# A change to a kernel

A Trainium2 kernel in raw Bass. Each change is traced through the code before it is run; then its result is given, and at the end why.

## The inputs

From the reference program:

~~~python
kernel_name = 'mk_conv_seq_d1_conv_nhwc192_r2_188ace'
~~~

The reference program's inputs, by name, type and shape:

~~~text
x: float32 [8, 64, 64, 96]
L0_conv_u_w: float32 [288, 96]
L0_conv_u_b: float32 [288]
L0_conv_v_w: float32 [288, 96]
L0_conv_v_b: float32 [288]
L0_conv_o_w: float32 [96, 288]
L0_conv_o_b: float32 [96]
L0_conv_rpe1_pos_w: float32 [256, 1]
L0_conv_rpe1_pos_b: float32 [256]
L0_conv_rpe1_lw: float32 [3, 256, 256]
L0_conv_rpe1_lb: float32 [3, 256]
L0_conv_rpe1_out_w: float32 [288, 256]
L0_conv_rpe1_out_b: float32 [288]
L0_conv_rpe2_pos_w: float32 [256, 1]
L0_conv_rpe2_pos_b: float32 [256]
L0_conv_rpe2_lw: float32 [3, 256, 256]
L0_conv_rpe2_lb: float32 [3, 256]
L0_conv_rpe2_out_w: float32 [288, 256]
L0_conv_rpe2_out_b: float32 [288]
~~~

## The kernel

This version passes the check below. Parts that the changes do not touch are left out, as marked.

~~~python
import itertools
import concourse.bass as bass
from concourse import mybir
from contextlib import ExitStack
IMAGES, HEIGHT, WIDTH, E = 8, 64, 64, 96
D = 288
RPE, LAYERS = 256, 3
EPS = 1e-8
P = 128
H = P // 2
NB = 4
STEPS = HEIGHT // 2
HALVES = IMAGES // NB
ALL_STEPS = HALVES * STEPS
KE = E + 1
NCH = D // E
UNIT = 8
UNITS = D // UNIT
RC = RPE // P
TOK = NB * P
# ... lines 21 to 29 stand in the diff
    f32, f32r, i32 = mybir.dt.float32, mybir.dt.float32r, mybir.dt.int32
    ALU, ACT, AX = mybir.AluOpType, mybir.ActivationFunctionType, mybir.AxisListType
    ctx = ExitStack()
    with ctx:
        base = -(-nc.sbuf_base // 32) * 32
        def place(name, shape, offset, dtype=f32):
            return nc.alloc_sbuf_tensor_at(name, shape, dtype, offset=base + offset)
        V_BYTES = STEPS * D * NB * 4
# ... lines 38 to 43 left out
        r_ob = place("r_ob", [1, 2, D], R0 + 16896)
        V = V_BYTES
        U_BYTES = D * NB * 4
        u_in = place("u_in", [P, CH, NB, D], V)
        x_e = place("x_e", [E, 2, TOK], V + 18432)
        x_e1 = place("x_e1", [E, CH, TOK], V + 18432)
# ... lines 50 to 89 stand in the diff
            return ctx.enter_context(nc.semaphore(name))
        x_all_loaded = sem("x_all_loaded")
        weights_loaded, wo_loaded, wo_split = sem("weights_loaded"), sem("wo_loaded"), sem("wo_split")
        w_split = sem("w_split")
        pos_loaded, rpe_loaded = sem("pos_loaded"), sem("rpe_loaded")
        zeroed, consts_ready, positions = sem("zeroed"), sem("consts_ready"), sem("positions")
        dve_chain, norm_chain = sem("dve_chain"), sem("norm_chain")
        rpe_squared, rpe_summed, rpe_diag = sem("rpe_squared"), sem("rpe_summed"), sem("rpe_diag")
        rpe_spread, rpe_normed, rpe_layer = sem("rpe_spread"), sem("rpe_normed"), sem("rpe_layer")
        a_ready, a_stored = sem("a_ready"), sem("a_stored")
        xn_loaded, squared, norms_summed, norms_ready = (
            sem("xn_loaded"), sem("squared"), sem("norms_summed"), sem("norms_ready"))
        xa_loaded = [sem(f"xa_loaded{k}") for k in range(2)]
        x_scaled, x_transposed, xh_ready, xl_ready = (
            sem("x_scaled"), sem("x_transposed"), sem("xh_ready"), sem("xl_ready"))
        projected, silu_done = sem("projected"), sem("silu_done")
        rows_set, g_rows_set = sem("rows_set"), sem("g_rows_set")
        ua_stored = [sem(f"ua_stored{k}") for k in range(2)]
        ub_stored = sem("ub_stored")
        u_loaded = [sem(f"u_loaded{k}") for k in range(CH)]
        ug_part, ug_ready, y_transposed = sem("ug_part"), sem("ug_ready"), sem("y_transposed")
        gh_ready, gl_ready = sem("gh_ready"), sem("gl_ready")
        o_projected, o_ready = sem("o_projected"), sem("o_ready")
        xe_loaded = [[sem(f"xe_loaded{h}{k}") for k in range((2, CH)[h])] for h in range(2)]
        o_stored = [[sem(f"o_stored{h}{k}") for k in range((2, CH)[h])] for h in range(2)]
# ... lines 115 to 122 stand in the diff
            engine.wait_ge(semaphore, count)
        def chunks(engine, body, alone=1, after=None, tail=2):
            for c in range(alone):
                body(c, c == 0, False)
            if after:
                after()
            with engine.Fori(alone, CHUNKS - tail) as c:
                body(c, False, False)
# ... lines 131 to 138 stand in the diff
            def rows_of(half, step, steps, i):
                j, first = step // (STEPS // 2), STEPS * half + 2 * (step % (STEPS // 2))
                return x[first:first + 2 * steps].rearrange("s (q c) (j i e) -> j i c (s q) e", q=2, j=2, i=2)[j, i]
# ... lines 142 to 144 left out
            def load_x_all(c):
                wait(sp, x_all_loaded, 32 * c)
                for i in range(2):
                    sp.dma_start(x_all[H * i:H * i + H, CH * c:CH * (c + 1)].rearrange("p s n e -> p (s n) e"),
                                 rows_of(0, CH * c, CH, i)).then_inc(x_all_loaded, 16)
            load_x_all(0)
            sp.dma_start(r_pw[:, 0], pos_w).then_inc(pos_loaded, 16)
            sp.dma_start(r_pw[:, 1], pos_b).then_inc(pos_loaded, 16)
            sp.dma_start(w_raw[0:E, 0], v_wT).then_inc(weights_loaded, 16)
            sp.dma_start(w_raw[E:KE, 0], v_b).then_inc(weights_loaded, 16)
            sp.dma_start(w_raw[0:E, 1], u_wT).then_inc(weights_loaded, 16)
            sp.dma_start(w_raw[E:KE, 1], u_b).then_inc(weights_loaded, 16)
            load_x_all(1)
            sp.dma_start(r_lb[:], lb).then_inc(rpe_loaded, 16)
# ... lines 159 to 163 left out
            sp.dma_start(wo_raw[0:E], o_wT.rearrange("(k c) e -> c k e", c=E)).then_inc(wo_loaded, 16)
            sp.dma_start(wo_raw[E:KE, 0], o_b).then_inc(wo_loaded, 16)
            def store_a():
                sp.wait_ge(a_ready, 2)
                for n in range(2):
# ... lines 169 to 177 stand in the diff
            def load_u(half, t, r):
                sp.dma_start(u_in[:, r % CH].rearrange("p n c -> p (n c)"),
                             u_dram[half, bass.ds(t, 1)].rearrange("s p m -> p (s m)")).then_inc(u_loaded[r % CH], 16)
            def store_u(half, t, source, stored):
                sp.wait_ge(silu_done, PAIRS * (STEPS * half + t) + PAIRS)
                sp.dma_start(u_dram[half, bass.ds(t, 1)].rearrange("s p m -> p (s m)"),
                             source.rearrange("p n c -> p (n c)")).then_inc(stored, 16)
            def load_xe(half, t, r):
                k = r % (2, CH)[half]
                sp.dma_start((x_e, x_e1)[half][:, k].rearrange("e (s m) -> e s m", s=2), tokens_of(x_eT, half, t)
                             ).then_inc(xe_loaded[half][k], 16)
            def store_out(half, t, r):
                k = r % (2, CH)[half]
                sp.wait_ge(o_ready, STEPS * half + t + 1)
                sp.dma_start(tokens_of(out, half, t), (x_e, x_e1)[half][:, k].rearrange("e (s m) -> e s m", s=2)
                             ).then_inc(o_stored[half][k], 16)
# ... lines 194 to 201 stand in the diff
                    sp.dma_start(stage[k][H * i:H * i + H].rearrange("p a k c -> p a (k c)"), runs
                                 ).then_inc(stage_loaded[k], 16)
            def after_networks():
# ... lines 205 to 210 stand in the diff
                for r in range(CH):
                    store_u(0, CH * c + r, u_in[:, r % 2], ua_stored[r % 2])
            for c in range(CHUNKS):
                if c == LAYERS + 1:
# ... lines 215 to 260 stand in the diff
                def body(c, first, last):
                    for r in range(CH):
                        t = CH * c + r
                        if not (first and r == 0) and not (last and r > 0):
                            sp.wait_ge(y_transposed, NCH * t)
                            load_u(0, t + 3, r + 3)
                        if t + 3 < STEPS:
                            sp.wait_ge(x_transposed, STEPS + t + 2)
                            load_xa(t + 3, r + 1)
                        if not first or r >= 2:
                            sp.wait_ge(o_stored[0][r % 2], 32 * c + 16 * (r // 2))
# ... lines 272 to 284 stand in the diff
                    for r in range(CH):
                        t = CH * c + r
                        if not (first and r == 0) and not (last and r > 0):
                            sp.wait_ge(y_transposed, NCH * STEPS + NCH * t)
                            load_u(1, t + 3, r + 3)
                        if not (first and r < CH - 1) and not (last and r == CH - 1):
                            up = (r + 1) // CH
                            sp.wait_ge(o_stored[1][(r + 1) % CH], 16 * c + 16 * up)
# ... lines 293 to 303 left out
            for k in range(2):
                sp.wait_ge(o_stored[0][k], 16 * (STEPS // 2))
            for k in range(CH):
                sp.wait_ge(o_stored[1][k], 16 * (STEPS // CH))
        @block.gpsimd
        def _(pool):
            nc.gpsimd.memset(ident[:], 0.0).then_inc(zeroed, 1)
            nc.gpsimd.memset(r_ones[:], 1.0).then_inc(zeroed, 1)
            pool.wait_ge(zeroed, 2)
            nc.gpsimd.affine_select(out=ident[:], in_=ident[:], compare_op=ALU.not_equal, fill=1.0, base=0,
                                    pattern=[[-1, P]], channel_multiplier=1).then_inc(consts_ready, 1)
            nc.gpsimd.iota(r_posi[:], pattern=[[-1, P]], base=WIDTH - 1, channel_multiplier=0).then_inc(positions, 1)
            pool.wait_ge(positions, 1)
            nc.gpsimd.tensor_copy(r_pos[:], r_posi[:]).then_inc(positions, 1)
            def scale(xs, source, r):
                factor = rn[:, bass.ds(xs * NB, NB)].unsqueeze(2).to_broadcast([P, NB, E])
                nc.gpsimd.tensor_tensor(out=xa[r % 2][:], in0=source, in1=factor, op=ALU.mult).then_inc(x_scaled, 1)
            def scale_a0(t, c, r):
# ... lines 322 to 329 stand in the diff
                nc.gpsimd.tensor_tensor(out=target, in0=source, in1=source, op=ALU.mult).then_inc(squared, 1)
            def square_a0(c, r):
                if r == 0:
                    pool.wait_ge(x_all_loaded, 32 * (c + 1))
                    wait(pool, norms_summed, c)
                square(x_all[:, bass.ds(CH * c + r, 1)].rearrange("p s n e -> p (s n) e"),
                       x_sq[:, NB * r:NB * (r + 1)])
            def square_a1(j):
                pool.wait_ge(xn_loaded, 32 * (j + 1))
                square(x_n[:], x_n[:])
# ... lines 340 to 342 left out
                square_a0(1, r)
            def phase_a(c, first, last):
# ... lines 345 to 362 stand in the diff
                return nc.gpsimd.tensor_tensor(
                    out=tile, in0=tile, in1=v[:, bass.ds(t * NB, NB), start:end], op=ALU.mult)
            def open_b(half):
                conv_through(pool, half, EARLY // UNIT - 1)
                gate(half, 0, 0, 1, 0, EARLY).then_inc(ug_part, 1)
                conv_through(pool, half, UNITS - 1)
# ... lines 369 to 385 stand in the diff
                    if not (last and r == CH - 1):
                        gate(1, CH * c + (r + 1), r + 1, c + 1 + (r + 1) // CH).then_inc(ug_ready, 1)
            chunks(pool, body1)
        @block.scalar
        def _(act):
            def high_x(xs, r, bank=X_BANK):
                act.wait_ge(x_transposed, xs + 1)
                wait(act, projected, PAIRS * (xs - 1))
                nc.scalar.copy(xh[r % 2][0:E], ps[0:E, bank]).then_inc(xh_ready, 1)
            def silu(xs, pair, target):
                act.wait_ge(projected, PAIRS * xs + (pair + 1))
                b = 2 * (pair % 2)
                nc.scalar.activation(target, ps[:, b:b + 2, 0:D], ACT.Silu).then_inc(silu_done, 1)
# ... lines 399 to 402 left out
            def silu_u(half, t, pair, tile, stored, count):
                wait(act, stored, count)
                silu(STEPS * half + t, 2 + pair, tile[:, 2 * pair:2 * pair + 2])
            def high_g(m, k, bank, tile, free):
                act.wait_ge(y_transposed, NCH * m + (k + 1))
                wait(act, o_projected, free)
                nc.scalar.copy(tile[0:E, 0, k], ps[0:E, bank]).then_inc(gh_ready, 1)
            high_x(0, 0)
            def phase_a(c, first, last):
                for r in range(CH):
# ... lines 413 to 415 left out
                    for pair in range(2):
                        silu_v(0, t, pair)
                    for pair in range(2):
                        silu_u(0, t, pair, u_in[:, r % 2], ua_stored[r % 2], 32 * c + 16 * (r // 2))
            chunks(act, phase_a)
            def phase_c(half):
# ... lines 422 to 442 stand in the diff
                    start = first and r == 0
                    if not start and not (last and r == CH - 1):
                        high_x(STEPS + t + 1, r + 1)
                    banks = [Y_BANK + (NCH * r + k) % 2 for k in range(NCH)]
                    if start:
                        for pair in range(2):
# ... lines 449 to 469 left out
        def _(dve):
# ... lines 471 to 475 left out
            def inverse(total, root, inv):
                ts, stt = nc.vector.tensor_scalar, nc.vector.scalar_tensor_tensor
                steps = [lambda: ts(root.bitcast(i32), total.bitcast(i32), 1, None, ALU.logical_shift_right),
                         lambda: ts(root.bitcast(i32), root.bitcast(i32), float(ROOT_GUESS), None, ALU.add)]
                for _ in range(3):
                    steps += [lambda: nc.vector.reciprocal(inv, root),
                              lambda: stt(out=inv, in0=inv, scalar=0.5, in1=total, op0=ALU.mult, op1=ALU.mult),
                              lambda: stt(out=root, in0=root, scalar=0.5, in1=inv, op0=ALU.mult, op1=ALU.add)]
                return steps + [lambda: ts(root, root, EPS, None, ALU.add)]
            for k in range(2):
                nc.vector.memset(xh[k][E:KE].bitcast(f32), 1.0).then_inc(rows_set, 1)
                nc.vector.memset(xl[k][E:KE].bitcast(f32), 0.0).then_inc(rows_set, 1)
            dve.wait_ge(x_all_loaded, 32)
            for r in (2, 3):
                nc.vector.tensor_tensor(out=x_sq[:, NB * r:NB * (r + 1)], in0=x_all[:, r], in1=x_all[:, r],
                                        op=ALU.mult).then_inc(squared, 1)
            dve.wait_ge(pos_loaded, 2 * 16)
            dve.wait_ge(positions, 2)
            for n in range(2):
                for c in range(RC):
# ... lines 496 to 498 left out
            def norms(first_step, steps, batch, layer=None):
                cols = steps * NB
                wide = cols if layer is None else cols + 2
                total, root, inv = (n_tmp[:, k, 0:wide] for k in range(3))
                small = [lambda: nc.vector.tensor_scalar(total[:, 0:cols], total[:, 0:cols], 1.0 / E, None, ALU.mult)]
                small += inverse(total, root, inv)
                small += [lambda: nc.vector.reciprocal(rn[:, bass.ds(first_step * NB, cols)], root[:, 0:cols])]
                links = len(small) - 1
                def piece(k):
                    if k == 0:
                        dve.wait_ge(norms_summed, batch + 1)
                        if layer is not None:
                            dve.wait_ge(rpe_summed, layer + 1)
                            nc.vector.tensor_scalar(total[:, cols:wide], ps[:, 7, 0:2 * P:P], 1.0 / RPE, None, ALU.mult)
                    else:
                        dve.wait_ge(norm_chain, links * batch + k)
                    small[k]().then_inc(norm_chain if k < links else norms_ready, 1)
                    if k == links and layer is not None:
                        link(nc.vector.reciprocal(inv[:, cols:wide], root[:, cols:wide]))
                        for n in range(2):
                            nc.vector.tensor_scalar(r_diag[:, n], ident[:], inv[:, cols + n:cols + n + 1], None,
                                                    ALU.mult).then_inc(rpe_diag, 1)
                return [lambda k=k: piece(k) for k in range(len(small))]
            def sum_squares(steps, x2, batch, squares):
                dve.wait_ge(squared, squares)
                nc.vector.reduce_sum(n_tmp[:, 0, 0:steps * NB], x2, axis=AX.X).then_inc(norms_summed, 1)
# ... lines 525 to 535 stand in the diff
            def rpe_square():
                nc.vector.tensor_tensor(out=r_sq[:], in0=r_h[:], in1=r_h[:], op=ALU.mult).then_inc(rpe_squared, 1)
            def rpe_norm(layer):
                dve.wait_ge(rpe_spread, layer + 1)
                for c in range(RC):
# ... lines 541 to 543 left out
            def rpe_finish(layer):
# ... lines 545 to 547 left out
                for n in range(2):
                    if layer == LAYERS:
                        nc.vector.tensor_copy(r_a[:, n], ps[:, 4 + n, 0:D]).then_inc(a_ready, 1)
# ... lines 551 to 558 left out
            def low_x(xs, r, bank=X_BANK):
                dve.wait_ge(xh_ready, xs + 1)
                nc.vector.tensor_tensor(out=xl[r % 2][0:E], in0=ps[0:E, bank], in1=xh[r % 2][0:E].bitcast(f32),
                                        op=ALU.subtract).then_inc(xl_ready, 1)
# ... lines 563 to 572 left out
            def phase_a(c, first, last):
                networks = isinstance(c, int) and c <= LAYERS
                for r in range(CH):
                    if not (last and r == CH - 1):
                        low_x(CH * c + (r + 1), r + 1)
                    if r == 0 and not last:
                        pieces = norms_a0(c + 1, c if networks else None)
# ... lines 580 to 591 left out
            for n, (w, raw) in enumerate(((wo[0:E], wo_raw[0:E]), (wo[E:KE, :, 0:1], wo_raw[E:KE, 0:1]))):
                nc.vector.tensor_copy(w[:, 0], raw).then_inc(wo_split, 1)
                dve.wait_ge(wo_split, 2 * n + 1)
                nc.vector.tensor_tensor(out=w[:, 1], in0=raw, in1=w[:, 0].bitcast(f32), op=ALU.subtract).then_inc(wo_split, 1)
            def phase_c(half):
# ... lines 597 to 637 stand in the diff
            def low_g(m, k, bank, tile):
                dve.wait_ge(gh_ready, NCH * m + (k + 1))
                nc.vector.tensor_tensor(out=tile[0:E, 1, k], in0=ps[0:E, bank], in1=tile[0:E, 0, k].bitcast(f32),
                                        op=ALU.subtract).then_inc(gl_ready, 1)
            def add_x(half, t, r, loads):
                k = r % (2, CH)[half]
                tile = (x_e, x_e1)[half][:, k]
                dve.wait_ge(xe_loaded[half][k], loads)
                dve.wait_ge(o_projected, STEPS * half + t + 1)
                bank = O_BANK if half == 0 else 6 + r % 2
                nc.vector.tensor_tensor(out=tile, in0=ps[0:E, bank], in1=tile, op=ALU.add).then_inc(o_ready, 1)
            def body0(c, first, last):
                for r in range(CH):
                    t = CH * c + r
                    start = first and r == 0
# ... lines 653 to 670 stand in the diff
                for r in range(CH):
                    t = CH * c + r
                    if not first or r >= 2:
                        add_x(1, t - 2, r + 2, 16 * c + (16 if r >= 2 else 0))
                    for k in range(NCH):
                        low_g(STEPS + t, k, NCH * (r % 2) + k, g1[r % 2])
            phase_c(0)
            set_rows(0, [g])
            for tile, value in ((xh[1], 1.0), (xl[1], 0.0)):
                nc.vector.memset(tile[E:KE].bitcast(f32), value).then_inc(rows_set, 1)
            chunks(dve, body0)
            phase_c(1)
            set_rows(1, g1)
            chunks(dve, body1)
            for t in range(STEPS - 2, STEPS):
                add_x(1, t, t, 16 * CHUNKS)
        @block.tensor
        def _(pe):
# ... lines 689 to 721 left out
            def transpose_x(xs, r, bank=X_BANK):
                pe.wait_ge(x_scaled, xs + 1)
                wait(pe, xl_ready, xs)
                for n in range(NB):
                    last = nc.tensor.transpose(ps[0:E, bank, n * P:(n + 1) * P], xa[r % 2][:, n], ident[:])
                last.then_inc(x_transposed, 1)
# ... lines 728 to 744 left out
            def project_out(m, tile, bank, free, which=range(NCH)):
                for k in which:
# ... lines 747 to 749 left out
                    rows = KE if k == 0 else E
# ... lines 751 to 753 left out
                    if k == NCH - 1:
                        last.then_inc(o_projected, 1)
            pe.wait_ge(consts_ready, 1)
            transpose_x(0, 0)
            pe.wait_ge(rows_set, 4)
            pe.wait_ge(w_split, 4)
            def phase_a(c, first, last):
                for r in range(CH):
# ... lines 762 to 766 left out
                    for pair in range(PAIRS):
                        project(t, r, pair)
            chunks(pe, phase_a, LAYERS + 1)
            def phase_c(half):
                def transpose_v(n):
# ... lines 772 to 832 stand in the diff
                    xs = STEPS + t
# ... lines 834 to 843 stand in the diff
                        transpose_g(0, t, r, k, banks[k], 0 if start else NCH * t + (k - 1))
                    if not start:
                        if first and r == 1:
                            pe.wait_ge(rows_set, 6)
                        for pair in range(2):
                            project(xs, r, pair)
                    transpose_g(0, t, r, 2, banks[2], NCH * t + 1)
                    project(xs, r, 2)
                    if start:
# ... lines 853 to 904 left out
~~~

## The check

Each version is built for the chip and then run in the instruction-level simulator with its race detector on. The run must end, and the outputs must be finite and agree with the reference within bounds. A version can fail by a data race, a semaphore race, a deadlock, NaN or inf, wrong values, a read of memory that it has not written, or a refusal by the build. The simulator fills memory that was never written with NaN and refuses most reads of bytes that still belong to an earlier tile.

## Change 1, to the kernel above

~~~diff
--- before.py
+++ after.py
@@ -21,9 +21,7 @@
 CH = 4
 CHUNKS = STEPS // CH
 PAIRS = 4
-NORM_STEPS = 2
 STAGES = 3
-YSETS = 3
 EARLY = 256
 ROOT_GUESS = 0x1FBD1DF5
 def tno_kernel(nc, x, x_eT, u_wT, u_b, v_wT, v_b, o_wT, o_b, pos_w, pos_b, lwT, lb, out_wT, out_b, out):
@@ -50,40 +48,39 @@
         XHL = [22528, 28160]
         xh = [place(f"xh{k}", [KE, TOK], V + XHL[k], f32r) for k in range(2)]
         xl = [place(f"xl{k}", [KE, TOK], V + XHL[k] + 2048, f32r) for k in range(2)]
-        xa = [place(f"xa{k}", [P, NB, E], V + (26624, 32256)[k]) for k in range(2)]
-        u_out = place("u_out", [P, NB, D], V + 33792)
-        g = place("g", [KE, 2, NCH, TOK], V + 38400, f32r)
+        xa = [place(f"xa{k}", [P, NB, E], V + (26624, 49152)[k]) for k in range(2)]
+        u_out = place("u_out", [P, NB, D], V + 32256)
+        g = place("g", [KE, 2, NCH, TOK], V + 36864, f32r)
         g1 = [place(f"g1{k}", [KE, 2, NCH, TOK], V + 26624 + 12288 * k, f32r) for k in range(2)]
-        stage = [place(f"stage{k}", [P, 2, H, UNIT], V + (9216, 46592, 13824)[k]) for k in range(STAGES)]
-        toepA = [place(f"toepA{k}", [P, UNIT, H], V + (50688, 30208)[k]) for k in range(2)]
-        toepB = [place(f"toepB{k}", [P, UNIT, H], V + (28160, 32256)[k]) for k in range(2)]
-        vt = [place(f"vt{k}", [P, UNIT, P], V + 38400 + 4096 * k) for k in range(2)]
-        r_diag = place("r_diag", [P, 2, P], V + 33792)
-        r_pos = place("r_pos", [P, P], V + 34816)
-        r_ones = place("r_ones", [P, P], V + 35328)
-        r_posi = place("r_posi", [P, P], V + 35840, i32)
-        r_h = place("r_h", [P, 2, RC, P], V + 38400)
-        r_sq = place("r_sq", [P, 2, RC, P], V + 40448)
-        r_in = place("r_in", [P, 2, RC, P], V + 42496)
-        x_sq = place("x_sq", [P, CH * NB, E], V + 44544)
+        x_n = place("x_n", [P, CH * NB, E], V + 18432)
+        stage = [place(f"stage{k}", [P, 2, H, UNIT], V + U_BYTES * (2, 3, 1)[k]) for k in range(STAGES)]
+        toepA = [place(f"toepA{k}", [P, UNIT, P], V + (50688, 40960)[k]) for k in range(2)]
+        toepB = [place(f"toepB{k}", [P, UNIT, P], V + (28160, 32256)[k]) for k in range(2)]
+        vt = [place(f"vt{k}", [P, UNIT, P], V + (36864, 45056)[k]) for k in range(2)]
+        r_h = place("r_h", [P, 2, RC, P], V + 36864)
+        r_sq = place("r_sq", [P, 2, RC, P], V + 38912)
+        r_in = place("r_in", [P, 2, RC, P], V + 40960)
+        x_sq = place("x_sq", [P, CH * NB, E], V + 43008)
         r_a = place("r_a", [P, 2, D], V + 50688)
-        r_pw = place("r_pw", [P, 2, 2, RC], V + 52992)
-        r_lb = place("r_lb", [P, 2, LAYERS, RC], V + 53024)
-        K = V + 53120
+        r_diag = place("r_diag", [P, 2, P], V + 52992)
+        r_pos = place("r_pos", [P, P], V + 54016)
+        r_ones = place("r_ones", [P, P], V + 54528)
+        r_posi = place("r_posi", [P, P], V + 55040, i32)
+        wo_raw = place("wo_raw", [KE, NCH, E], V + 55552)
+        r_pw = place("r_pw", [P, 2, 2, RC], V + 32256)
+        r_lb = place("r_lb", [P, 2, LAYERS, RC], V + 32288)
+        K = V + 56704
         wv = place("wv", [KE, 2, D], K, f32r)
         wu = place("wu", [KE, 2, D], K + 2304, f32r)
         wo = place("wo", [KE, 2, NCH, E], K + 4608, f32r)
         ident = place("ident", [P, P], K + 6912)
-        swap = place("swap", [P, P], K + 7424)
-        rn = place("rn", [P, ALL_STEPS * NB], K + 7936)
-        x_n = place("x_n", [P, NORM_STEPS * NB, E], K + 8960)
-        wo_raw = place("wo_raw", [KE, NCH, E], K + 8960)
-        n_tmp = place("n_tmp", [P, 3, CH * NB + 2], K + 12032)
-        assert base + K + 12256 <= nc.sbuf_usable_end
+        rn = place("rn", [P, ALL_STEPS * NB], K + 7424)
+        n_tmp = place("n_tmp", [P, 3, CH * NB + 2], K + 8448)
+        assert base + K + 8672 <= nc.sbuf_usable_end
         ps = ctx.enter_context(nc.psum_tensor("ps", [P, 8, 512], f32))
         X_BANK, O_BANK, Y_BANK = 6, 7, 4
         VT_BANK = 4
-        SET_BANK = [0, 2, 6]
+        SET_BANK = [0, 2]
         u_dram = nc.dram_tensor("u_dram", (HALVES, STEPS, P, D * NB), f32, kind="Internal").ap()
         a_dram = nc.dram_tensor("a_dram", (2, UNITS, P, UNIT), f32, kind="Internal").ap()
         def sem(name):
@@ -115,8 +112,8 @@
         stage_loaded = [sem(f"stage_loaded{k}") for k in range(STAGES)]
         toepA_ready, toepB_ready = sem("toepA_ready"), sem("toepB_ready")
         vt_transposed, vt_ready = sem("vt_transposed"), sem("vt_ready")
-        a_done, rows_half, conv_done = sem("a_done"), sem("rows_half"), sem("conv_done")
-        y_nat, y_cross = sem("y_nat"), sem("y_cross")
+        toep_zeroed = sem("toep_zeroed")
+        columns_done, conv_done, conv_out = sem("columns_done"), sem("conv_done"), sem("conv_out")
         def wait(engine, semaphore, count):
             if isinstance(count, int) and count <= 0:
                 return
@@ -131,8 +128,7 @@
             for c in range(CHUNKS - tail, CHUNKS):
                 body(c, False, c == CHUNKS - 1)
         def conv_through(engine, half, unit):
-            engine.wait_ge(y_nat, UNITS * half + unit + 1)
-            engine.wait_ge(y_cross, 2 * (UNITS * half + unit + 1))
+            engine.wait_ge(conv_out, UNITS * half + unit + 1)
         block = ctx.enter_context(nc.Block())
         @block.sync
         def _(sp):
@@ -169,9 +165,9 @@
                     sp.dma_start(a_dram[n].rearrange("u k c -> k u c"),
                                  r_a[:, n].rearrange("p (u c) -> p u c", c=UNIT)).then_inc(a_stored, 16)
             def load_norms(j):
-                wait(sp, norms_summed, CHUNKS + j)
+                sp.wait_ge(norms_summed, CHUNKS + j)
                 for i in range(2):
-                    sp.dma_start(x_n[H * i:H * i + H], rows_of(1, NORM_STEPS * j, NORM_STEPS, i)).then_inc(xn_loaded, 16)
+                    sp.dma_start(x_n[H * i:H * i + H], rows_of(1, CH * j, CH, i)).then_inc(xn_loaded, 16)
             def load_xa(t, r):
                 for i in range(2):
                     sp.dma_start(xa[r % 2][H * i:H * i + H], rows_of(1, t, 1, i)).then_inc(xa_loaded[r % 2], 16)
@@ -194,8 +190,8 @@
             def load_stage(half, n):
                 k = n % STAGES
                 if n >= STAGES:
-                    sp.wait_ge(toepA_ready, UNITS * half + n - STAGES + 1)
-                    sp.wait_ge(toepB_ready, UNITS * half + n - STAGES + 1)
+                    sp.wait_ge(toepA_ready, 2 * (UNITS * half + n - STAGES + 1))
+                    sp.wait_ge(toepB_ready, 2 * (UNITS * half + n - STAGES + 1))
                 src = a_dram[0, n]
                 runs = bass.AP(src.tensor, src.offset, [[UNIT, H], [UNITS * P * UNIT, 2], [1, H * UNIT]])
                 for i in range(2):
@@ -205,6 +201,7 @@
                 store_a()
                 sp.wait_ge(a_stored, 32)
                 load_stage(0, 0)
+                load_stage(0, 1)
             def phase_a(c, first, last):
                 if c + 3 < CHUNKS:
                     load_x_all(c + 3)
@@ -215,46 +212,34 @@
                     after_networks()
                 phase_a(c, c == 0, c == CHUNKS - 1)
             def phase_c(half):
-                extra = {}
                 if half == 0:
-                    sp.wait_ge(norms_summed, CHUNKS)
-                    load_stage(0, 1)
-                    load_stage(0, 2)
-                    sp.wait_ge(wo_split, 4)
+                    sp.wait_ge(ua_stored[1], 16 * (STEPS // 2))
                     load_norms(0)
-                    extra[12] = lambda: load_norms(1)
-                    extra[24] = lambda: load_norms(2)
-                else:
-                    sp.wait_ge(y_transposed, NCH * STEPS)
-                    load_stage(1, 2)
-                    sp.wait_ge(o_projected, STEPS)
-                    load_stage(1, 1)
+                load_stage(half, 2)
                 for n in range(STAGES, UNITS):
                     load_stage(half, n)
-                    if n in extra:
-                        extra[n]()
-                    if n == 4:
-                        for k in range(2):
-                            if half == 0:
-                                sp.wait_ge(ua_stored[k], 16 * (STEPS // 2))
-                            else:
-                                sp.wait_ge(ub_stored, 16 * STEPS)
-                            load_u(half, k, k)
-                    if n == 6:
-                        if half:
-                            for k in range(2):
-                                sp.wait_ge(o_stored[0][k], 16 * (STEPS // 2))
+                    if half == 0 and n % 4 == 2 and n // 4 < CHUNKS:
+                        load_norms(n // 4)
+                    if n == 24:
+                        if half == 0:
+                            sp.wait_ge(ua_stored[0], 16 * (STEPS // 2))
+                            load_xa(0, 0)
+                            load_xa(1, 1)
                         else:
-                            load_xa(0, 0)
-                        for k in range((2, CH)[half]):
-                            load_xe(half, k, k)
-                sp.wait_ge(toepA_ready, UNITS * half + UNITS)
-                sp.wait_ge(toepB_ready, UNITS * half + UNITS)
-                load_u(half, 2, 2)
-                load_u(half, 3, 3)
-                if half == 0:
-                    sp.wait_ge(conv_done, 2 * UNITS)
-                    load_xa(1, 1)
+                            sp.wait_ge(ub_stored, 16 * STEPS)
+                        load_u(half, 0, 0)
+                if half:
+                    for k in range(2):
+                        sp.wait_ge(o_stored[0][k], 16 * (STEPS // 2))
+                else:
+                    sp.wait_ge(norms_summed, 2 * CHUNKS)
+                for k in range((2, CH)[half]):
+                    load_xe(half, k, k)
+                for k in (2, 3, 1):
+                    n = UNITS - STAGES + (2, 3, 1).index(k)
+                    sp.wait_ge(toepA_ready, 2 * (UNITS * half + n + 1))
+                    sp.wait_ge(toepB_ready, 2 * (UNITS * half + n + 1))
+                    load_u(half, k, k)
             def phase_b0():
                 sp.wait_ge(x_transposed, STEPS + 1)
                 load_xa(2, 2)
@@ -272,13 +257,13 @@
                             load_xe(0, t, r)
                         if not (first and r == 0):
                             store_out(0, t - 1, r + 1)
-                        if r % 2 == 0 and 2 * c + r // 2 + 3 < CHUNKS * 2:
-                            load_norms(2 * c + (r // 2 + 3))
+                        if t == STEPS - 1:
+                            for n in range(2):
+                                sp.wait_ge(y_transposed, NCH * (t + n))
+                                load_stage(1, n)
                         store_u(1, t, u_out, ub_stored)
                 for c in range(CHUNKS):
                     body(c, c == 0, c == CHUNKS - 1)
-                sp.wait_ge(y_transposed, NCH * (STEPS - 1))
-                load_stage(1, 0)
                 store_out(0, STEPS - 1, STEPS - 1)
             def phase_b1():
                 def body(c, first, last):
@@ -322,8 +307,8 @@
                 pool.wait_ge(norms_ready, c + 1)
                 wait(pool, x_transposed, t - 1)
                 scale(t, x_all[:, bass.ds(t, 1)].rearrange("p s n e -> p (s n) e"), r)
-            def scale_a1(t, loads, pair, r):
-                pool.wait_ge(norms_ready, CHUNKS + pair + 1)
+            def scale_a1(t, loads, chunk, r):
+                pool.wait_ge(norms_ready, CHUNKS + chunk + 1)
                 pool.wait_ge(xa_loaded[r % 2], 32 * loads)
                 scale(STEPS + t, xa[r % 2][:], r)
             def square(source, target):
@@ -345,18 +330,28 @@
                 for r in range(CH):
                     scale_a0(CH * c + r, c, r)
                     if first and r == 0:
-                        for k in range(2):
-                            nc.gpsimd.tensor_copy(swap[:, H * k:H * k + H], ident[:, H - H * k:P - H * k]
-                                                  ).then_inc(consts_ready, 1)
                         square_a0(1, CH - 2)
                         square_a0(1, CH - 1)
                     if not (isinstance(c, int) and c >= CHUNKS - 2):
                         for k in ((), (0,), (1,), (2, 3))[r]:
                             square_a0(c + 2, k)
             chunks(pool, phase_a)
-            for j in range(3):
+            def zero(tile, count):
+                for k in range(2):
+                    nc.gpsimd.memset(tile[H * k:H * k + H, :, H - H * k:P - H * k], 0.0).then_inc(toep_zeroed, 1)
+                    pool.wait_ge(toep_zeroed, count + k + 1)
+            pool.wait_ge(a_stored, 32)
+            zero(toepA[0], 0)
+            pool.wait_ge(norms_summed, CHUNKS)
+            pool.wait_ge(x_scaled, STEPS)
+            zero(toepA[1], 2)
+            zero(toepB[1], 4)
+            pool.wait_ge(projected, PAIRS * STEPS)
+            zero(toepB[0], 6)
+            for j in range(CHUNKS):
                 square_a1(j)
-            scale_a1(0, 1, 0, 0)
+            for t in range(2):
+                scale_a1(t, 1, 0, t)
             def gate(half, t, r, loads, start=0, end=D):
                 pool.wait_ge(u_loaded[r % CH], 16 * CHUNKS * half + 16 * loads)
                 tile = u_in[:, r % CH, :, start:end]
@@ -369,17 +364,20 @@
                 pool.wait_ge(ug_part, half + 1)
                 gate(half, 0, 0, 1, EARLY, D).then_inc(ug_ready, 1)
             open_b(0)
-            scale_a1(1, 1, 0, 1)
             def body0(c, first, last):
                 for r in range(CH):
                     t = CH * c + r
                     if not (last and r == CH - 1):
                         gate(0, t + 1, r + 1, c + 1 + (r + 1) // CH).then_inc(ug_ready, 1)
                     if not (last and r >= CH - 2):
-                        scale_a1(t + 2, 2 * c + (r // 2 + 2), 2 * c + (r // 2 + 1), r)
-                    if r % 2 and not (isinstance(c, int) and 2 * c + r // 2 + 3 >= 2 * CHUNKS):
-                        square_a1(2 * c + (r // 2 + 3))
+                        scale_a1(t + 2, 2 * c + (r // 2 + 2), c + (r + 2) // CH, r)
             chunks(pool, body0)
+            pool.wait_ge(projected, 2 * PAIRS * STEPS)
+            zero(toepB[0], 8)
+            pool.wait_ge(o_projected, STEPS)
+            zero(toepA[1], 10)
+            pool.wait_ge(ub_stored, 16 * STEPS)
+            zero(toepB[1], 12)
             open_b(1)
             def body1(c, first, last):
                 for r in range(CH):
@@ -422,21 +420,21 @@
                 def evacuate_vt(n):
                     N = UNITS * half + n
                     act.wait_ge(vt_transposed, N + 1)
-                    wait(act, conv_done, 2 * (N - 1))
+                    wait(act, conv_done, N - 1)
                     nc.scalar.copy(vt[n % 2][:], ps[:, VT_BANK:VT_BANK + 2].rearrange("p b (c m) -> p (b c) m", m=P)
                                    ).then_inc(vt_ready, 1)
                 def evacuate_y(n):
-                    act.wait_ge(conv_done, 2 * (UNITS * half + n + 1))
-                    nc.scalar.copy(v[:, :, UNIT * n:UNIT * n + NB],
-                                   ps[:, SET_BANK[n % YSETS]].rearrange("p (c m) -> p m c", m=P)).then_inc(y_nat, 1)
+                    act.wait_ge(conv_done, UNITS * half + n + 1)
+                    bank = SET_BANK[n % 2]
+                    nc.scalar.copy(v[:, :, UNIT * n:UNIT * n + UNIT],
+                                   ps[:, bank:bank + 2].rearrange("p b (c m) -> p m (b c)", m=P)).then_inc(conv_out, 1)
                 evacuate_vt(0)
-                evacuate_vt(1)
                 for n in range(UNITS):
+                    if n + 1 < UNITS:
+                        evacuate_vt(n + 1)
+                    elif half == 0:
+                        high_x(STEPS, 0)
                     evacuate_y(n)
-                    if n + 2 < UNITS:
-                        evacuate_vt(n + 2)
-                    elif n + 2 == UNITS and half == 0:
-                        high_x(STEPS, 0, VT_BANK)
             def body0(c, first, last):
                 for r in range(CH):
                     t = CH * c + r
@@ -525,11 +523,11 @@
             def sum_a0(c):
                 sum_squares(CH, x_sq[:], c, CH * (c + 1))
             def sum_a1(j):
-                sum_squares(NORM_STEPS, x_n[:], CHUNKS + j, CH * CHUNKS + j + 1)
+                sum_squares(CH, x_n[:], CHUNKS + j, CH * CHUNKS + j + 1)
             def norms_a0(c, layer=None):
                 return norms(CH * c, CH, c, layer)
             def norms_a1(j):
-                return norms(STEPS + NORM_STEPS * j, NORM_STEPS, CHUNKS + j)
+                return norms(STEPS + CH * j, CH, CHUNKS + j)
             def run(pieces):
                 for piece in pieces:
                     piece()
@@ -597,41 +595,39 @@
                 def toeplitz(axis, n):
                     N = UNITS * half + n
                     dve.wait_ge(stage_loaded[n % STAGES], 32 * ((UNITS // STAGES) * half + n // STAGES + 1))
-                    target = (toepA, toepB)[axis][n % 2]
-                    nc.vector.tensor_copy(target[:], stage[n % STAGES][:, axis].rearrange("p k c -> p c k")[:, :, ::-1]
-                                          ).then_inc((toepA_ready, toepB_ready)[axis], 1)
-                def evacuate_crossed(n):
                     for k in range(2):
-                        to, of = slice(H * k, H * k + H), slice(H - H * k, P - H * k)
+                        rows = slice(H * k, H * k + H)
                         nc.vector.tensor_copy(
-                            v[to, :, UNIT * n + NB:UNIT * n + UNIT],
-                            ps[of, SET_BANK[n % YSETS] + 1].rearrange("p (c m) -> p m c", m=P)
-                        ).then_inc(y_cross, 1)
+                            (toepA, toepB)[axis][n % 2][rows, :, rows],
+                            stage[n % STAGES][rows, axis].rearrange("p k c -> p c k")[:, :, ::-1]
+                        ).then_inc((toepA_ready, toepB_ready)[axis], 1)
                 toeplitz(0, 0)
                 if half:
                     add_x(0, STEPS - 1, STEPS - 1, 16 * (STEPS // 2))
                 dve.wait_ge(projected, PAIRS * STEPS * (half + 1))
                 toeplitz(1, 0)
+                if half:
+                    dve.wait_ge(o_projected, STEPS)
                 toeplitz(0, 1)
-                dve.wait_ge(x_transposed, STEPS * (half + 1))
                 if half:
                     dve.wait_ge(ub_stored, 16 * STEPS)
                 toeplitz(1, 1)
                 for n in range(UNITS):
                     if n + 2 < UNITS:
-                        dve.wait_ge(a_done, 2 * (UNITS * half + n + 1))
+                        dve.wait_ge(columns_done, UNITS * half + n + 1)
                         toeplitz(0, n + 2)
-                    dve.wait_ge(conv_done, 2 * (UNITS * half + n + 1))
-                    evacuate_crossed(n)
+                    if half == 0 and n % 4 == 0 and n // 4 < CHUNKS:
+                        sum_a1(n // 4)
+                        pieces = iter(norms_a1(n // 4))
+                    if half == 0:
+                        run(itertools.islice(pieces, 4))
                     if n + 2 < UNITS:
+                        dve.wait_ge(conv_done, UNITS * half + n + 1)
                         toeplitz(1, n + 2)
-                    if half == 0 and n in (6, 16):
-                        sum_a1((n - 6) // 10)
-                        run(norms_a1((n - 6) // 10))
-                    if half == 0 and n == UNITS - 2:
-                        low_x(STEPS, 0, VT_BANK)
+                if half == 0:
+                    low_x(STEPS, 0)
             def set_rows(half, tiles):
-                dve.wait_ge(conv_done, 2 * UNITS * (half + 1))
+                dve.wait_ge(conv_done, UNITS * (half + 1))
                 for tile in tiles:
                     for k, value in enumerate((1.0, 0.0)):
                         nc.vector.memset(tile[E:KE, k, 0].bitcast(f32), value).then_inc(g_rows_set, 1)
@@ -653,18 +649,11 @@
                     if not start and not (last and r == CH - 1):
                         low_x(STEPS + t + 1, r + 1)
                     banks = [Y_BANK + (NCH * r + k) % 2 for k in range(NCH)]
-                    between = iter(())
                     low_g(t, 0, banks[0], g)
                     low_g(t, 1, banks[1], g)
                     if not start:
                         add_x(0, t - 1, r + 1, 32 * c + 16 * ((r - 1) // 2) + 16)
-                    if r % 2 == 0 and not last:
-                        j = 2 * c + (r // 2 + 2)
-                        sum_a1(j)
-                        between = iter(norms_a1(j))
-                    run(itertools.islice(between, 4))
                     low_g(t, 2, banks[2], g)
-                    run(between)
                     if start:
                         low_x(STEPS + 1, 1)
             def body1(c, first, last):
@@ -772,61 +761,45 @@
                     N = UNITS * half + n
                     wait(pe, vt_ready, N)
                     for c in range(UNIT):
-                        last = nc.tensor.transpose(
-                            ps[:, VT_BANK + c // NB, (c % NB) * P:(c % NB + 1) * P],
-                            v[:, :, UNIT * n + c],
-                            (ident, swap)[c // NB][:])
+                        last = nc.tensor.transpose(ps[:, VT_BANK + c // NB, (c % NB) * P:(c % NB + 1) * P],
+                                                   v[:, :, UNIT * n + c], ident[:])
                     last.then_inc(vt_transposed, 1)
+                def zeroed_for(n):
+                    return ((2, 8), (4, 6)) if half == 0 else ((2, 10), (12, 14))
                 def along_columns(n):
                     N = UNITS * half + n
-                    pe.wait_ge(toepA_ready, N + 1)
-                    if n >= YSETS:
-                        conv_through(pe, half, n - YSETS)
-                    bank = SET_BANK[n % YSETS]
-                    for c in range(NB):
-                        for k, h, b in ((0, 0, 0), (1, 1, 0), (0, 1, 1), (1, 0, 1)):
-                            of, to, ch = slice(H * k, H * k + H), slice(H * h, H * h + H), NB * b + c
-                            last = nc.tensor.matmul(ps[to, bank + b, c * P:(c + 1) * P], toepA[n % 2][of, ch],
-                                                    v[of, :, UNIT * n + ch],
-                                                    start=(c == 0), stop=False, skip_group_check=True)
-                            if c == NB - 1 and b:
-                                last.then_inc(a_done, 1)
-                def along_rows(n, part):
+                    if n < 2:
+                        pe.wait_ge(toep_zeroed, zeroed_for(n)[n][0])
+                    pe.wait_ge(toepA_ready, 2 * (N + 1))
+                    if n >= 2:
+                        conv_through(pe, half, n - 2)
+                    for c in range(UNIT):
+                        last = nc.tensor.matmul(ps[:, SET_BANK[n % 2] + c // NB, (c % NB) * P:(c % NB + 1) * P],
+                                                toepA[n % 2][:, c], v[:, :, UNIT * n + c],
+                                                start=(c % NB == 0), stop=False, skip_group_check=True)
+                    last.then_inc(columns_done, 1)
+                def along_rows(n):
                     N = UNITS * half + n
-                    if part == 0:
-                        pe.wait_ge(vt_ready, N + 1)
-                        pe.wait_ge(toepB_ready, N + 1)
-                    else:
-                        pe.wait_ge(rows_half, 2 * (N + 1))
-                    bank = SET_BANK[n % YSETS]
-                    for c in range(NB):
-                        for j in range(2):
-                            rows, b = slice(H * j, H * j + H), (j + part) % 2
-                            ch = NB * b + c
-                            last = nc.tensor.matmul(ps[:, bank + b, c * P + H * j:c * P + H * j + H],
-                                                    vt[n % 2][rows, ch], toepB[n % 2][rows, ch],
-                                                    start=False, stop=True, skip_group_check=True)
-                            if c == NB - 1:
-                                last.then_inc((rows_half, conv_done)[part], 1)
+                    if n < 2:
+                        pe.wait_ge(toep_zeroed, zeroed_for(n)[n][1])
+                    pe.wait_ge(vt_ready, N + 1)
+                    pe.wait_ge(toepB_ready, 2 * (N + 1))
+                    for c in range(UNIT):
+                        last = nc.tensor.matmul(ps[:, SET_BANK[n % 2] + c // NB, (c % NB) * P:(c % NB + 1) * P],
+                                                vt[n % 2][:, c], toepB[n % 2][:, c],
+                                                start=False, stop=True, skip_group_check=True)
+                    last.then_inc(conv_done, 1)
                 pe.wait_ge(silu_done, PAIRS * STEPS * (half + 1) - 2)
                 transpose_v(0)
                 for n in range(UNITS):
-                    if n == 0:
-                        pe.wait_ge(silu_done, PAIRS * STEPS * (half + 1) - 1)
-                    elif n == 1:
-                        pe.wait_ge(silu_done, PAIRS * STEPS * (half + 1))
-                    elif n == 2:
-                        wait(pe, o_ready, STEPS * half)
+                    if n < 2:
+                        pe.wait_ge(silu_done, PAIRS * STEPS * (half + 1) - 1 + n)
                     along_columns(n)
-                    if n:
-                        along_rows(n - 1, 1)
                     if n + 1 < UNITS:
                         transpose_v(n + 1)
                     elif half == 0:
-                        pe.wait_ge(vt_ready, UNITS)
-                        transpose_x(STEPS, 0, VT_BANK)
-                    along_rows(n, 0)
-                along_rows(UNITS - 1, 1)
+                        transpose_x(STEPS, 0)
+                    along_rows(n)
             def body0(c, first, last):
                 for r in range(CH):
                     t = CH * c + r
@@ -834,10 +807,9 @@
                     start = first and r == 0
                     banks = [Y_BANK + (NCH * r + k) % 2 for k in range(NCH)]
                     if start:
-                        conv_through(pe, 0, UNITS - 2)
                         for pair in range(2):
+                            conv_through(pe, 0, UNITS - 2 + pair)
                             project(xs, r, pair)
-                        conv_through(pe, 0, UNITS - 1)
                     elif not (last and r == CH - 1):
                         transpose_x(xs + 1, r + 1)
                     for k in range(2):
~~~

### Trace

1. The hunks in order.
 - Constants: NORM_STEPS and YSETS go.
 - Placement: xa[1], u_out, g, two of the stage tiles, toepA[1], vt, most r_* tiles, x_sq, x_n and wo_raw move.
 - Semaphores: toep_zeroed, columns_done and conv_out replace a_done, rows_half, y_nat and y_cross.
 - SP: load_norms takes CH steps, stage waits double, a second early stage load appears, and phase_c and phase_b0 are reordered.
 - Pool: zero() is added, eight square_a1 calls run before open_b(0), and swap copies go.
 - ACT: evacuate_y copies two banks, and high_x uses bank 6.
 - DVE: toeplitz writes two diagonal blocks, norms run inside phase_c, and evacuate_crossed goes.
 - PE: full 128-row matmuls and new waits.

2. Space in bytes. V = 32*288*4*4 = 147456. Old end: 53120 + 12256 = 65376. New end: 56704 + 8672 = 65376. The total is unchanged, and n_tmp needs 216 bytes of the 224 after 8448. It fits.

3. New map, relative to V:
 - u_in 0-18432; stage0 9216-13312, stage1 13824-17920, stage2 4608-8704
 - x_e 18432-22528, x_e1 18432-26624
 - xh0 22528-24576, xl0 24576-26624, xa0 26624-28160
 - xh1/xl1 28160-32256, same as toepB0; toepB1 32256-36352 inside u_out 32256-36864
 - vt0 36864-40960, toepA1 40960-45056, vt1 45056-49152, all inside g 36864-49152
 - xa1 49152-50688; toepA0 50688-54784 over r_a, r_diag, r_pos and part of r_ones
 - x_n: 16*96*4 = 6144 bytes, so 18432-24576. This covers x_e and all of xh0.

4. Do the off-diagonal zeros exist before PE reads them? zero(): k=0 takes rows 0-63, columns 64-127; k=1 takes rows 64-127, columns 0-63. DVE fills `[rows, :, rows]`. Half 0 counts: A0 2, A1 4, B1 6, B0 8, and zeroed_for gives (2, 8), (4, 6). Half 1: B0 10, A1 12, B1 14, and it gives (2, 10), (12, 14). A0 is not rezeroed; between the halves g ends at 49152 and xa1 at 50688, so nothing touches it. Closed by these counts.

5. Are those zero writes ordered after the old users? A0: `pool.wait_ge(a_stored, 32)`, after the networks. A1 over r_in and x_sq: `norms_summed, CHUNKS`. B0 over xh1/xl1: `projected, PAIRS * STEPS`. Half 1: B0 waits projected 256, A1 waits o_projected 32, B1 waits ub_stored 512. DVE has matching waits before toeplitz(1,0), (0,1) and (1,1). Ordered.

6. Does the convolution keep its sense? Columns: out = toepA.T @ v with a block-diagonal toepA, one `start` at c%4==0 per bank. The Trainium skill (PSUM) says that this clears the bank's bits over the quadrants written; all 128 partitions are written, so later columns overwrite and along_rows adds. Rows: vt is the plain transpose and toepB is block-diagonal. The eight channels fill two banks, and ACT's "p b (c m) -> p m (b c)" puts them back in order. Same sums.

7. PE/ACT/DVE handshakes. n=0: transpose_v(0), columns(0), transpose_v(1) after vt_ready 1, rows(0) raises conv_done 1. ACT: vt(0), vt(1), y(0). n=2: columns waits conv_out 1. n=35: transpose_x(32,0), rows(35); ACT's high_x needs x_transposed 33, issued before rows(35). DVE's toeplitz(0, n+2) waits columns_done n+1, and toeplitz(1, n+2) waits conv_done n+1. Banks: sets 0-3, vt 4-5, x 6. Silu thresholds 126, 127, 128 free v, banks 0-1 and banks 2-3. No cycle and no shared bank.

8. Norm traffic. SP sends load_norms(0) before stage 2, then at n=6 the second, up to n=30 for the eighth, each after norms_summed 8+j. DVE sums j at n=4j; j=1 at n=4 follows toeplitz(0,6), whose stage SP sends before load_norms(1). For j=7 SP's stage 30 needs toepA_ready 56 (unit 27, DVE n=25), and norms_summed 15 comes at n=24. The 14 norm pieces run in four slices of four. No deadlock. load_xe waits norms_summed 16, so x_e is safe from x_n.

9. u_in and stage reuse. Tail loads: slot 2 waits unit 33 (stage0), slot 3 unit 34 (stage1), slot 1 unit 35 (stage2). Phase_b0, t=31: load_stage(1,0) waits y_transposed 93 (slot 2, t=30), and load_stage(1,1) waits 96 (slot 3, t=31). Reaching 96 needs no store_u(1,31), since ACT's silu for that step needs only the earlier ub_stored. It proceeds.

10. x_n against xh0. Phase A's readers of xh0 end before `sp.wait_ge(ua_stored[1], 16 * (STEPS // 2))`, which implies silu_done 128, so there is no race. But which bytes survive? xh is [KE, TOK], with row 96 holding 1.0 from `nc.vector.memset(xh[k][E:KE].bitcast(f32), 1.0)`. load_norms fills x_n on all partitions, 96 included, and square_a1 squares in place. On partition 96, bytes 22528-24576 now hold x squared.

11. Is row 96 of xh0 written again? high_x writes `xh[r % 2][0:E]` only. After phase_c(0) DVE restores `((xh[1], 1.0), (xl[1], 0.0))`, giving rows_set 6, exactly the count PE waits for. xh[0] is absent. Before the change nothing in half 0 covered 22528-24576, since x_n was at K + 8960. xl0 from 24576 stays zero.

12. Effect. In half 1 every even step (xs = 32, 34, ...) projects from xh[0]. The weights' row E comes from v_b and u_b, so the bias is multiplied by a squared input instead of 1. The project body is left out, but w_raw[E:KE] and the ones row have no other printed purpose. The result is finite. It is harmless only if both drawn biases are zero, which the printed lines do not settle. The chain squared, sum, norms_ready, x_scaled, xh_ready, xl_ready, with toepA_ready for the last sum of x_n, orders the accesses, so no race is reported first.

13. Weighing: ordering, space, banks and zeroing all close. The one fault is the lost ones row of xh[0] under the enlarged x_n, on every schedule. With nonzero biases, half of the second group's steps are expected to be wrong by far more than rounding. The forecast is finite wrong values, with the remaining doubt lying in the unseen bias draw.

Verdict before the run: it gives wrong values (chance of passing: 27 in 100).

### Result

The version read memory that it had not written, or went out of bounds.

~~~text
RuntimeError: Attempt to read data for sbuf tensor xh0_58 (id: 15) accessed memory that's potentially conflicting with
  - x_n_68 (line 34, 
~~~

## Trying a fix

Steps 10 and 11 found it: the message names `xh0_58` as read and `x_n_68` (line 34) as conflicting owner, then is cut. A repair must rewrite the ones row of `xh[0]` and make PE wait for it before the first step's `project`.

~~~diff
--- before.py
+++ after.py
@@ -666,5 +666,5 @@
             phase_c(0)
             set_rows(0, [g])
-            for tile, value in ((xh[1], 1.0), (xl[1], 0.0)):
+            for tile, value in ((xh[0], 1.0), (xh[1], 1.0), (xl[1], 0.0)):
                 nc.vector.memset(tile[E:KE].bitcast(f32), value).then_inc(rows_set, 1)
             chunks(dve, body0)
@@ -808,4 +808,5 @@
                     banks = [Y_BANK + (NCH * r + k) % 2 for k in range(NCH)]
                     if start:
+                        pe.wait_ge(rows_set, 7)
                         for pair in range(2):
                             conv_through(pe, 0, UNITS - 2 + pair)
@@ -816,6 +817,4 @@
                         transpose_g(0, t, r, k, banks[k], 0 if start else NCH * t + (k - 1))
                     if not start:
-                        if first and r == 1:
-                            pe.wait_ge(rows_set, 6)
                         for pair in range(2):
                             project(xs, r, pair)
~~~

Four early memsets and three after `phase_c(0)` make `rows_set` 7. DVE has by then waited for the last `norms_summed`, so row 96 is free of `x_n`; `high_x` rewrites rows 0 to 95. PE has issued its last `along_rows` before the new wait, so DVE's `conv_done` wait can end and no cycle appears. No space is added. A second fault in the moved tiles or the left-out lines remains possible, but a pass is more likely. Chance of passing: 77 in 100.

The patched version passed the check.

The pass confirms that the fault was the ones row of `xh[0]`, overwritten by `x_n` and read by the first half-1 projection; the patched version was not run on a chip. This cures the fault and keeps the larger `x_n`. "A repair must rewrite" is too strong: placing `x_n` clear of the bytes of `xh[0]`, where there is room, would serve too. The wait for 7 adds some order: the first step needs only the fifth increment, while the `xh[1]` and `xl[1]` rows are first needed at `r == 1`. No run tested the three hunks apart.

## Why change 1 failed

The deciding rule is the check's own: most reads of bytes that still belong to an earlier tile are refused, whatever value they hold. Before the change `x_n` lay at K + 8960, clear of `xh[0]`, so the row written once at the start survived.

A chip keeps the squared inputs in that row, so the bias row would be scaled by them; the result is wrong unless the biases are zero. This is inferred, since the body of `project` is left out, and it was not run on a chip.

The trace in hindsight. Steps 10 and 11 found the real cause. The error is in steps 12 and 13: "The result is finite" and "The forecast is finite wrong values". They asked what number the bytes held and never applied the stated check, which "refuses most reads of bytes that still belong to an earlier tile". The first half-1 projection therefore stops the run before any comparison, whatever the biases are. That also removes the bias doubt behind the 27 in 100.

Step 11's `rows_set` count of 6 is right for the failing version: four at the start and two after `phase_c(0)`. With the row of `xh[0]` added, the patched version reaches 7.

To carry over. When a tile is enlarged or moved over another, check that every part of the other that it overwrites and that is read later is first rewritten under its own name. A row that is written only once, at the start, is easy to miss. If it is not, this check refuses most such reads, as it did here, before wrong values can be compared.
